# A change to a kernel

A Trainium2 kernel in raw Bass. Each change is traced through the code before it is run; then its result is given, and at the end why.

## The inputs

From the reference program:

~~~python
kernel_name = 'mk_adj_resnorm_d4_adj_r2_9172c1'
~~~

The reference program's inputs, by name, type and shape:

~~~text
x: float32 [4096, 128]
adj: float32 [4096, 4096]
L0_gnn_kernel: float32 [128, 128]
L0_gnn_bias: float32 [128]
L0_gnn_beta: float32 [4096]
L1_gnn_W1: float32 [128, 20]
L1_gnn_b1: float32 [20]
L1_gnn_W2: float32 [20, 20]
L1_gnn_b2: float32 [20]
L1_gnn_W3: float32 [20, 128]
L1_gnn_b3: float32 [128]
L2_gnn_W: float32 [128, 128]
L2_gnn_b: float32 [128]
L3_gnn_W_l: float32 [128, 128]
L3_gnn_W_r: float32 [128, 128]
L3_gnn_W_h: float32 [128, 128]
L3_gnn_W_g: float32 [128, 128]
L3_gnn_gamma: float32 [1]
~~~

## The kernel

This version passes the check below. Parts that the changes do not touch are left out, as marked.

~~~python
from contextlib import ExitStack
import numpy as np
import concourse.bass as bass
from concourse import mybir
F32 = mybir.dt.float32
F32R = mybir.dt.float32r
ALU = mybir.AluOpType
ACT = mybir.ActivationFunctionType
AX_X = mybir.AxisListType.X
P = 128
N = 4096
D = 128
H = 20
NB = N // P
CB = 4
CW = CB * P
NC = NB // CB
GB = 2
NG = NB // GB
RB = 4
NS = NG - RB // GB
# ... lines 22 to 32 stand in the diff
HL = 4
XP = 4
EPS = 1e-5
LAST_HALF = (2, 3)
SQRT_GUARD = 1e-8
QB = 2
QW = QB * P
NQ = NB // QB
NSTEP = NB // 2
# ... lines 42 to 48 stand in the diff
    "vw": (3,), "xfin": (5,), "mm1": range(6), "rr": (0,), "mm2": (1, 2), "tx": (0, 3), "mu": (0, 3),
}
def done(stage, s, c):
    return c + (1 + NC * sum(q < s for q in STAGES[stage]))
def build(nc, adj_s, adj_r, x_dram, beta_in, ident_in, comb_in, w, out):
    with ExitStack() as ctx:
        def sb(name, shape, dt=F32, on=ctx):
            return on.enter_context(nc.sbuf_tensor(name, shape, dt))
        def bank(name):
            return ctx.enter_context(nc.psum_tensor(name, [P, CW], F32))
# ... lines 59 to 65 stand in the diff
        w3 = sb("w3", [2 * H, D])
        w_l2 = sb("w_l2", [P, D])
        w_q, w_k, w_h, w_g = (sb(n, [P, D]) for n in ("w_q", "w_k", "w_h", "w_g"))
        bias0 = sb("bias0", [P, D])
        bias3, bias_l2 = sb("bias3", [1, D]), sb("bias_l2", [1, D])
        b1, b2 = sb("b1", [H, 1]), sb("b2", [H, 1])
# ... lines 72 to 78 stand in the diff
        ve, std, rstd, nmr = (sb(n, [P, CB]) for n in ("ve", "std", "rstd", "nmr"))
        mv_all = sb("mv_all", [P, NB * 2])
# ... lines 81 to 86 stand in the diff
        with ExitStack() as swp:
            resident = sb("resident", [P, NC * RW], F32, swp)
            raw = sb("raw", [P, RAW, TW], F32, swp)
            t_hi = sb("t_hi", [P, HL, TW], F32R, swp)
            t_lo = sb("t_lo", [P, HL, TW], F32R, swp)
            at = sb("at", [P, CW], F32, swp)
            xt = sb("xt", [P, CW], F32, swp)
            xb = sb("xb", [P, CW], F32, swp)
            xs = sb("xs", [P, CW], F32, swp)
            xn = sb("xn", [P, CW], F32, swp)
            bx = sb("bx", [P, CW], F32, swp)
            rsum = sb("rsum", [P, TW], F32, swp)
        with ExitStack() as att:
# ... lines 100 to 109 left out
            mx = [sb(f"mx{i}", [P, QB * NC], F32, att) for i in range(2)]
# ... lines 111 to 116 left out
            ve_a, std_a, rstd_a, nmr_a = (sb(n, [P, NB], F32, att) for n in ("ve_a", "std_a", "rstd_a", "nmr_a"))
        acc = [bank("acc0"), bank("acc1")]
        rs = [bank("rs0"), bank("rs1")]
        e0, e1, e2, e3 = (bank(f"e{i}") for i in range(4))
        def sem(name):
            return ctx.enter_context(nc.semaphore(name))
        past_wait = sem("past_wait")
# ... lines 124 to 130 stand in the diff
        S = {k: sem(f"s_{k}") for k in STAGES}
        (k_mm, k_hi_done, k_lo_done, q_mm, q_hi_done, q_lo_done, s_mm, s_copied, max_done, negmax,
         exped, t_mm, ph_done, pl_done, pv_mm, bt_done, oh_mm, ct_done, og_mm, lsum_done, lrec_done,
         lg_done, o1_done, o2_done, sa_done, ga_done, mva_done, fin_ve, fin_std, fin_rc, fin_nmr,
         fin_x, fin_xa) = (sem(n) for n in (
# ... lines 136 to 138 left out
        def cols(t, c, width=CW):
            return t[:, c * width:(c + 1) * width] if isinstance(c, int) else t[:, bass.ds(c * width, width)]
        def blocks(ap, n=CB):
            return ap.rearrange("p (b f) -> p b f", b=n)
        def spread(ap, n=CB, width=D):
# ... lines 144 to 151 stand in the diff
                    step(s, i * 2 + 2, 0)
                    step(s, i * 2 + 3, 1)
        def tile_blocks(s, g):
            return GB - 1 if s in LAST_HALF and g == NS - 1 else GB
        def first(c):
            return isinstance(c, int) and c == 0
        def before(s, c):
            return (s - 1, NC - 1) if first(c) else (s, c - 1)
        def tile_no(s, c, g):
            return c * NS + (NC * NS * s + g)
        def landed(s, c, g):
            per = (NS - 1 - g % RAW) // RAW + 1
            return c * (16 * per) + 16 * (per * NC * s + g // RAW + 1)
        def wait_slot(sp, s, c, g):
            if g >= RAW:
                qs, qc, qg = s, c, g - RAW
# ... lines 168 to 178 stand in the diff
            return t[:, g * GB * D:(g + 1) * GB * D]
        def block_of(t, b):
            return t[:, b * D:(b + 1) * D]
        def pairs(eng, pair):
            pair(0, 0, True, False)
            pair(1, 1, False, False)
            with eng.Fori(0, (NQ - 4) // 2) as i:
# ... lines 186 to 192 left out
        LN_PARTS = ((0, NB - 2 * QB), (NB - 2 * QB, NB))
# ... lines 194 to 205 left out
                  (gamma, w["L3_gnn_gamma"].partition_broadcast(P)), (beta, beta_in)]
        n_const = 16 * len(consts)
        def kept_block(c):
            return cols(kept_part, c)
# ... lines 210 to 216 stand in the diff
            elif s in (1, 2, 3):
                eng.wait_ge(S["uw"], done("uw", s - 1, g * GB // CB))
            elif s == 4:
                eng.wait_ge(S["vw"], done("vw", 3, g * GB // CB))
            else:
                eng.wait_ge(S["xw"], done("xw", 4, g * GB // CB))
        block = ctx.enter_context(nc.Block())
        @block.sync
        def _(sp):
            def tile(c, g):
                return rows(adj_s, c * NS + g)
            def rows(t, n):
                return t[n] if isinstance(n, int) else t[bass.ds(n, 1)].rearrange("a p n -> (a p) n")
            def step(s, c, par):
                for g in range(NS):
# ... lines 232 to 240 stand in the diff
                        if not first(c):
                            sp.wait_ge(res_in, c * 16)
                        sp.dma_start(cols(resident, c, RW), rows(adj_r, c)).then_inc(res_in, 16)
                    if not (s == 0 and first(c) and g < RAW):
# ... lines 245 to 251 stand in the diff
                else:
                    sp.wait_ge(fin_x, sum(not r[2] for r in RESULT[:n]) + 1)
                sp.dma_start(out[:, a * D:b * D], v[:, a * D:b * D]).then_inc(out_done, 16)
            sp.wait_ge(out_done, 16 * len(RESULT))
        @block.gpsimd
# ... lines 257 to 264 stand in the diff
                        pool.wait_ge(S["resid"], done("resid", 4, NC - 1))
                    else:
                        pool.wait_ge(S["xfin"], done("xfin", 5, c) - 1)
                        pool.wait_ge(S["mm1"], done("mm1", 5, c) - 1)
                    pool.wait_ge(S["xw"], done("xw", 4, NC - 1))
                else:
                    if not (s == 0 and first(c)):
                        pool.wait_ge(S["resid"], done("resid", s, c) - 1)
                        pool.wait_ge(S["xw"], done("xw", s, c) - 1)
                alone(pool)
                if s == 0:
                    nc.gpsimd.tensor_tensor(blocks(xb[:, :]), blocks(cols(x, c)), over_blocks(bias0[:, :]),
                                            ALU.add).then_inc(S["xb"], 1)
                else:
                    nc.gpsimd.tensor_copy(xb[:, :], cols(x, c)).then_inc(S["xb"], 1)
            def step(s, c, par):
                has_before = not (s == 0 and first(c))
                ps, pc = before(s, c)
                if has_before and ps in STAGES["xb"]:
                    keep_old_x(ps, pc)
                if s == 0:
                    if not first(c):
                        pool.wait_ge(pe_acc, c)
                        alone(pool)
                    nc.gpsimd.tensor_tensor(blocks(bx[:, :]), blocks(cols(x, c)), spread(cols(beta, c, CB)),
                                            ALU.mult).then_inc(S["bx"], 1)
                if has_before and ps in STAGES["xw"]:
                    pool.wait_ge(S["norm"], done("norm", ps, pc))
                    alone(pool)
                    nc.gpsimd.tensor_copy(cols(x, pc), xn[:, :]).then_inc(S["xw"], 1)
            chunks(pool, step)
            keep_old_x(5, NC - 1)
# ... lines 297 to 303 stand in the diff
            def evacuate(s, c, par):
                act.wait_ge(pe_acc, c + (NC * s + 1))
                if not (s == 0 and first(c)):
# ... lines 307 to 314 stand in the diff
                    nc.scalar.activation(sq[:, :], e1[:, 0:CB], ACT.Sqrt).then_inc(S["sq"], 1)
                elif s in (1, 2):
                    act.wait_ge(S["mm1"], done("mm1", s, c))
                    nc.scalar.activation(xt[0:H, :], e2[0:H, :], ACT.Relu,
                                         bias=(b1 if s == 1 else b2)[:, 0:1]).then_inc(S["h1"], 1)
                elif s == 5:
                    act.wait_ge(S["mm1"], done("mm1", s, c))
                    nc.scalar.activation(cols(v, c), e2[:, :], ACT.Copy).then_inc(S["ht"], 1)
# ... lines 323 to 326 left out
            def normalise(s, c):
                if s in STAGES["norm"]:
                    act.wait_ge(S["rstd"], done("rstd", s, c))
                    if not (s == 0 and first(c)):
                        act.wait_ge(S["xw"], done("xw", s, c) - 1)
                    for b in range(CB):
                        i = nc.scalar.activation(block_of(xn, b), block_of(xs, b), ACT.Identity,
                                                 bias=nmr[:, b:b + 1], scale=rstd[:, b:b + 1])
                    i.then_inc(S["norm"], 1)
            def transposed(s, c):
                if s in STAGES["xt"]:
                    act.wait_ge(S["tx"], done("tx", s, c))
                    if not (s == 0 and first(c)):
                        act.wait_ge(S["mu"], done("mu", s, c) - 1)
                    nc.scalar.activation(xt[:, :], e2[:, :], ACT.Copy).then_inc(S["xt"], 1)
            def next_h(s, c):
                if s in STAGES["uw"]:
                    if s == 0:
                        act.wait_ge(S["mu"], done("mu", s, c))
                        if first(c):
# ... lines 347 to 349 left out
                    nc.scalar.activation(blocks(cols(v, c))[:, :, 0:H],
                                         e3[:, 0:CB * H].rearrange("p (b h) -> p b h", b=CB),
                                         ACT.Copy).then_inc(S["uw"], 1)
            def step(s, c, par):
# ... lines 354 to 367 stand in the diff
                        if g == 2:
                            evacuate(ps, pc, 1 - par)
                        if g == 4:
                            second(ps, pc)
                        if g == 8:
                            deviation(ps, pc)
                        if g == 10:
                            normalise(ps, pc)
                        if g == 12:
                            transposed(ps, pc)
                if has_before:
                    next_h(ps, pc)
            chunks(act, step)
            for g in range(NS, NG):
                stationary_hi(5, g)
            evacuate(5, NC - 1, 1)
            second(5, NC - 1)
            def keys_hi(c):
                act.wait_ge(k_mm, c + 1)
                nc.scalar.activation(cols(k_hi, c), (acc[0], e3)[c % 2][:, :], ACT.Copy).then_inc(k_hi_done, 1)
            def query_hi(q, par):
                act.wait_ge(q_mm, q + 1)
                nc.scalar.activation(q_hi[:, par, :], e0[:, QW:2 * QW], ACT.Copy).then_inc(q_hi_done, 1)
            def exponent(q, par, j, rb):
                if j == 0 and rb == 0 and not (isinstance(q, int) and q < 2):
# ... lines 393 to 395 left out
                part = pb[par][:, rb, j * EW:(j + 1) * EW]
                nc.scalar.activation(part, part, ACT.Exp, bias=nm[par][:, rb:rb + 1],
                                     accum_out=ls[par][:, rb * EQ + j:rb * EQ + j + 1]).then_inc(exped, 1)
            def pair(q, par, is_first, is_last):
                for k in range(NSTEP):
# ... lines 401 to 403 left out
                    nc.scalar.activation(p_hi[:, k % 2, :], (e2, e3)[k % 2][:, :], ACT.Copy).then_inc(ph_done, 1)
# ... lines 405 to 412 left out
                    if not is_first and k == 3:
                        act.wait_ge(pv_mm, q * NSTEP)
                        if not (isinstance(q, int) and q < 2):
                            act.wait_ge(oh_mm, q - 1)
                        nc.scalar.activation(bt[:, :], acc[1 - par][:, 0:QW], ACT.Copy).then_inc(bt_done, 1)
                    if not is_first and k == 7:
                        act.wait_ge(oh_mm, q)
                        nc.scalar.activation(ct[:, :], e0[:, 0:QW], ACT.Copy).then_inc(ct_done, 1)
                    if not is_last and k == 11 and not (isinstance(q, int) and q + 2 >= NQ):
                        query_hi(q + 2, par)
            def last_deviation(part):
                a, b = LN_PARTS[part]
                act.wait_ge(fin_ve, part + 1)
                nc.scalar.activation(std_a[:, a:b], ve_a[:, a:b], ACT.Sqrt).then_inc(fin_std, 1)
            def last_norm(k):
                a, b = ACT_LN[k]
                act.wait_ge(fin_nmr, 1)
                for n in range(a, b):
                    i = nc.scalar.activation(block_of(v, n), block_of(x, n), ACT.Identity,
# ... lines 432 to 434 left out
            for c in range(NC):
# ... lines 436 to 443 left out
            nc.scalar.activation(bt[:, :], acc[1][:, 0:QW], ACT.Copy).then_inc(bt_done, 1)
            act.wait_ge(oh_mm, NQ)
            nc.scalar.activation(ct[:, :], e0[:, 0:QW], ACT.Copy).then_inc(ct_done, 1)
            last_deviation(1)
# ... lines 448 to 469 stand in the diff
                nc.vector.tensor_tensor(rsum[:, 0:CW], rsum[:, 0:CW], rsum[:, CW:2 * CW],
                                        ALU.add).then_inc(S["rr"], 1)
            def stationary_lo(s, g, n):
                dve.wait_ge(st_hi_done, n + 1)
                if s in NARROW:
                    hi, src = blocks(group(st_hi, g)), blocks(group(v, g))
                    nc.vector.tensor_tensor(hi[:, :, H:2 * H], src[:, :, 0:H], hi[:, :, 0:H].bitcast(F32),
                                            ALU.subtract).then_inc(st_lo_done, 1)
                else:
                    nc.vector.tensor_tensor(group(st_lo, g), group(source(s), g), group(st_hi, g).bitcast(F32),
                                            ALU.subtract).then_inc(st_lo_done, 1)
            def degrees(s, c):
                if first(c):
                    dve.wait_ge(const_in, n_const)
                dve.wait_ge(S["sq"], done("sq", s, c))
                nc.vector.tensor_tensor(deg[:, :], e1[:, 0:CB], cols(beta, c, CB), ALU.add).then_inc(S["deg"], 1)
                nc.vector.tensor_scalar(dg2[:, :], sq[:, :], SQRT_GUARD, None, ALU.add).then_inc(S["dg2"], 1)
# ... lines 487 to 489 left out
                nc.vector.reciprocal(cols(dinv, c, CB), dg2[:, :]).then_inc(S["dinv0"], 1)
            def residual_1(s, c):
                if s in STAGES["resid"]:
                    dve.wait_ge(S["mm1"], done("mm1", s, c))
                    if not (s == 0 and first(c)):
# ... lines 495 to 500 left out
                    elif s == 3:
                        dve.wait_ge(S["xb"], done("xb", s, c))
                        nc.vector.scalar_tensor_tensor(out=xs[:, :], in0=e0[:, :], scalar=0.0, in1=xb[:, :],
                                                       op0=ALU.max, op1=ALU.add).then_inc(S["t1"], 1)
                    else:
                        nc.vector.tensor_tensor(blocks(xs[:, :]), blocks(e0[:, :]), spread(cols(dinv, c, CB)),
                                                ALU.mult).then_inc(S["t1"], 1)
            def residual_2(s, c):
                if s in STAGES["resid"]:
                    dve.wait_ge(S["t1"], done("t1", s, c))
                    if s == 3:
                        nc.vector.scalar_tensor_tensor(out=xs[:, :], in0=xs[:, :], scalar=0.0, in1=xb[:, :],
                                                       op0=ALU.max, op1=ALU.add).then_inc(S["resid"], 1)
                    else:
                        dve.wait_ge(S["xb"], done("xb", s, c))
                        nc.vector.tensor_tensor(xs[:, :], xs[:, :], xb[:, :], ALU.add).then_inc(S["resid"], 1)
                elif s == 5:
                    dve.wait_ge(S["mm1"], done("mm1", s, c))
                    dve.wait_ge(S["xb"], done("xb", s, c))
                    nc.vector.tensor_tensor(cols(x, c), e0[:, :], xb[:, :], ALU.add).then_inc(S["xfin"], 1)
            def statistics(s, c):
                if s in STAGES["bst"]:
                    dve.wait_ge(S["resid"], done("resid", s, c))
                    for b in range(CB):
                        i = nc.vector.bn_stats(stats[:, b, :], block_of(xs, b))
# ... lines 526 to 540 left out
            def laplacian_h(c):
                dve.wait_ge(S["mu"], done("mu", 3, c))
                nc.vector.tensor_tensor(blocks(cols(v, c)), blocks(e3[:, :]), spread(cols(dinv, c, CB)),
                                        ALU.mult).then_inc(S["vw"], 1)
            def step(s, c, par):
# ... lines 546 to 561 stand in the diff
                        if s == 4 and first(c):
                            laplacian_h(NC - 2)
                    if has_before:
                        if g == 4:
                            residual_1(ps, pc)
                        if g == 5:
                            residual_2(ps, pc)
                        if g == 6:
                            statistics(ps, pc)
# ... lines 571 to 583 stand in the diff
                nc.vector.tensor_tensor(cols(k_lo, c), (acc[0], e3)[c % 2][:, :], cols(k_hi, c).bitcast(F32),
                                        ALU.subtract).then_inc(k_lo_done, 1)
            def query_lo(q, par):
                dve.wait_ge(q_hi_done, q + 1)
                nc.vector.tensor_tensor(q_lo[:, par, :], e0[:, QW:2 * QW], q_hi[:, par, :].bitcast(F32),
                                        ALU.subtract).then_inc(q_lo_done, 1)
            def scores(q, par, u):
                rb, j = divmod(u, NC)
                dve.wait_ge(s_mm, q * (QB * NC) + (u + 1))
                nc.vector.tensor_scalar(pb[par][:, rb, j * CW:(j + 1) * CW], rs[u % 2][:, :], 1.0, None, ALU.mult,
                                        ALU.max, accum_out=mx[par][:, u:u + 1]).then_inc(s_copied, 1)
                if j == NC - 1:
                    dve.wait_ge(s_copied, q * (QB * NC) + (u + 1))
                    nc.vector.reduce_max(mxr[:, rb:rb + 1], mx[par][:, rb * NC:(rb + 1) * NC],
# ... lines 598 to 609 left out
            def finish_add(q):
                dve.wait_ge(lg_done, q + 1)
                dve.wait_ge(og_mm, q + 1)
                nc.vector.tensor_tensor(blocks(o_s[:, :], QB), blocks(e1[:, 0:QW], QB), spread(lg[:, :], QB),
                                        ALU.mult).then_inc(o1_done, 1)
                dve.wait_ge(o1_done, q + 1)
                nc.vector.tensor_tensor(cols(x, q, QW), o_s[:, :], cols(x, q, QW), ALU.add).then_inc(o2_done, 1)
            def finish_stats(q):
                dve.wait_ge(o2_done, q + 1)
                for b in range(QB):
                    i = nc.vector.bn_stats(stats_a[:, b, :], cols(x, q * QB + b, D))
# ... lines 621 to 627 left out
                nc.vector.tensor_copy(cols(mv_all, q, 2 * QB), mv_a[:, :, :].rearrange("p b t -> p (b t)")).then_inc(
                    mva_done, 1)
            def pair(q, par, is_first, is_last):
                for k in range(NSTEP):
                    dve.wait_ge(ph_done, q * NSTEP + (k + 1))
                    nc.vector.tensor_tensor(p_lo[:, k % 2, :], (e2, e3)[k % 2][:, :],
                                            p_hi[:, k % 2, :].bitcast(F32), ALU.subtract).then_inc(pl_done, 1)
# ... lines 635 to 649 left out
                    if not is_last and k == 11 and not (isinstance(q, int) and q + 2 >= NQ):
                        query_lo(q + 2, par)
            mva = mv_all[:, :].rearrange("p (b t) -> p b t", t=2)
            def last_variance(part):
                a, b = LN_PARTS[part]
                dve.wait_ge(mva_done, b // QB)
                nc.vector.tensor_scalar(ve_a[:, a:b], mva[:, a:b, 1], EPS, None, ALU.add).then_inc(fin_ve, 1)
            def last_scales(part):
                a, b = LN_PARTS[part]
                dve.wait_ge(fin_std, part + 1)
                nc.vector.reciprocal(rstd_a[:, a:b], std_a[:, a:b]).then_inc(fin_rc, 1)
                dve.wait_ge(fin_rc, part + 1)
                nc.vector.scalar_tensor_tensor(out=nmr_a[:, a:b], in0=mva[:, a:b, 0], scalar=-1.0,
                                               in1=rstd_a[:, a:b], op0=ALU.mult, op1=ALU.mult).then_inc(fin_nmr, 1)
                dve.wait_ge(fin_nmr, part + 1)
            def last_norm(a, b):
                for n in range(a, b):
                    i = nc.vector.tensor_scalar(block_of(v, n), block_of(x, n), rstd_a[:, n:n + 1],
# ... lines 668 to 670 left out
            for c in range(NC):
# ... lines 672 to 676 left out
            for u in range(NC - 3, QB * NC):
# ... lines 678 to 680 left out
            finish_add(NQ - 1)
            finish_stats(NQ - 1)
            last_variance(1)
            last_scales(1)
# ... lines 685 to 701 stand in the diff
                    for b in range(CB):
                        mm(e0[:, b * D:(b + 1) * D], ones_f[0:1, :], bias3[:, :], start=True, stop=False)
                        i = mm(e0[:, b * D:(b + 1) * D], at[0:2 * H, b * P:(b + 1) * P], w3[:, :],
                               start=False, stop=True)
                else:
                    if s == 4:
                        pe.wait_ge(S["t1"], done("t1", 4, c) - 1)
                    elif first(c):
                        pe.wait_ge(S["t1"], done("t1", 4, NC - 1))
                    else:
                        pe.wait_ge(S["xfin"], done("xfin", 5, c) - 1)
                    for b in range(CB):
                        i = mm(e0[:, b * D:(b + 1) * D], block_of(at, b), ident[:, :], is_transpose=True,
                               start=True, stop=True)
                    if s == 5:
                        if not first(c):
                            pe.wait_ge(S["ht"], done("ht", 5, c) - 1)
                        pe.wait_ge(S["xb"], done("xb", 5, c))
                        for b in range(CB):
                            i = mm(e2[:, b * D:(b + 1) * D], block_of(xb, b), ident[:, :], is_transpose=True,
                                   start=True, stop=True)
                i.then_inc(S["mm1"], 1)
            def epilogue_2(s, c):
                if s in (1, 2):
                    pe.wait_ge(S["h1"], done("h1", s, c))
                    pe.wait_ge(S["uw"], done("uw", s, c) - 1)
                    for b in range(CB):
                        i = mm(e3[:, b * H:(b + 1) * H], xt[0:H, b * P:(b + 1) * P],
                               w2[:, :] if s == 1 else ident[0:H, 0:H], start=True, stop=True)
                    i.then_inc(S["mm2"], 1)
            def epilogue_3(s, c):
                if s in (0, 3):
                    pe.wait_ge(S["norm"], done("norm", s, c))
                    for b in range(CB):
                        i = mm(e2[:, b * D:(b + 1) * D], block_of(xn, b), ident[:, :], is_transpose=True,
                               start=True, stop=True)
                    i.then_inc(S["tx"], 1)
            def epilogue_4(s, c):
                if s in (0, 3):
                    pe.wait_ge(S["xt"], done("xt", s, c))
                    if s == 0 and not first(c):
                        pe.wait_ge(S["uw"], done("uw", 0, c) - 1)
                    if s == 3:
                        if first(c):
                            pe.wait_ge(S["uw"], done("uw", 2, NC - 1))
                        else:
                            pe.wait_ge(S["vw"], done("vw", 3, c) - 1)
                    wide, rhs = (H, w1) if s == 0 else (D, w_l2)
                    for b in range(CB):
                        if s == 3:
                            mm(e3[:, b * D:(b + 1) * D], ones_f[0:1, :], bias_l2[:, :], start=True, stop=False)
                        i = mm(e3[:, b * wide:(b + 1) * wide], block_of(xt, b), rhs[:, :], start=(s == 0), stop=True)
                    i.then_inc(S["mu"], 1)
# ... lines 755 to 784 stand in the diff
                            epilogue_1(ps, pc, 1 - par)
                        if g == 5:
                            epilogue_2(ps, pc)
                        if g == 9:
                            epilogue_3(ps, pc)
                        if g == 11:
                            epilogue_4(ps, pc)
                    if s == 0 and g == 4:
                        if first(c):
                            pe.wait_ge(const_in, n_const)
# ... lines 795 to 803 stand in the diff
                        kept = range(RB)
                        wait_source(pe, s, NG - 1)
                    else:
                        kept = []
                    if tile_blocks(s, g) < GB:
                        if s == LAST_HALF[0]:
                            pe.wait_ge(kept_done, c + 1)
                        mm(a[:, :], block_of(st_hi, NS * GB - 1).bitcast(F32), kept_block(c), start=False, stop=False)
                    if s == 0 and len(kept) and kept[0] == 0:
                        pe.wait_ge(res_in, c * 16 + 16)
                    for j in kept:
                        i = mm(a[:, :], block_of(source(s), NS * GB + j), cols(resident, c * RB + j),
                               start=False, stop=(j == RB - 1))
                    if g == NS - 1:
                        i.then_inc(pe_acc, 1)
            chunks(pe, step)
            def keys(c):
                pe.wait_ge(S["ht"], done("ht", 5, c))
                if c == 0:
                    pe.wait_ge(S["at"], done("at", 5, NC - 2))
                elif c > 1:
                    pe.wait_ge(k_lo_done, c - 1)
                mm((acc[0], e3)[c % 2][:, :], w_k[:, :], cols(v, c), start=True, stop=True).then_inc(k_mm, 1)
            def query(q):
                if isinstance(q, int) and q == 0:
                    pe.wait_ge(S["xfin"], done("xfin", 5, NC - 1))
                elif isinstance(q, int) and q == 1:
                    pe.wait_ge(q_lo_done, 1)
                elif not (isinstance(q, int) and q == 2):
                    pe.wait_ge(ct_done, q - 2)
                mm(e0[:, QW:2 * QW], w_q[:, :], cols(v, q, QW), start=True, stop=True).then_inc(q_mm, 1)
            def scores(q, par, u):
                rb, j = divmod(u, NC)
                if u == 0:
                    pe.wait_ge(q_lo_done, q + 1)
                if not (isinstance(q, int) and q == 0 and u < 2):
                    pe.wait_ge(s_copied, q * (QB * NC) + (u - 1))
                if isinstance(q, int) and q == 0:
# ... lines 842 to 846 left out
                mm(rs[u % 2][:, :], ql, kh, start=False, stop=True).then_inc(s_mm, 1)
# ... lines 848 to 859 left out
            def out_h(q):
                pe.wait_ge(bt_done, q + 1)
                mm(e0[:, 0:QW], w_h[:, :], bt[:, :], start=True, stop=True).then_inc(oh_mm, 1)
            def out_g(q):
# ... lines 864 to 866 left out
                for b in range(QB):
                    i = mm(e1[:, b * D:(b + 1) * D], block_of(ct, b), w_g[:, :], start=True, stop=True)
                i.then_inc(og_mm, 1)
            def pair(q, par, is_first, is_last):
                for k in range(NSTEP):
# ... lines 872 to 876 left out
                    for u in range(2):
                        for rb in range(QB):
                            col = (2 * k + u) * P
                            i = mm(e[:, u * QW + rb * P:u * QW + (rb + 1) * P], pb[par][:, rb, col:col + P],
# ... lines 881 to 893 left out
                    if not is_last and k == 10 and not (isinstance(q, int) and q + 2 >= NQ):
                        query(q + 2)
            for c in range(NC):
                keys(c)
                if c == 1:
                    epilogue_1(5, NC - 1, 1)
                if c in (2, 4):
                    query(c // 2 - 1)
                if c > 2:
# ... lines 903 to 909 stand in the diff
            out_g(NQ - 1)
INPUTS = ["beta", "L0_gnn_kernel", "L0_gnn_bias", "L1_gnn_W1", "L1_gnn_b1", "L1_gnn_W2", "L1_gnn_b2", "L1_gnn_W3",
          "L1_gnn_b3", "L2_gnn_W", "L2_gnn_b", "L3_gnn_W_l", "L3_gnn_W_r", "L3_gnn_W_h", "L3_gnn_W_g",
          "L3_gnn_gamma"]
def kernel(**inputs):
# ... lines 915 to 917 left out
    adj = np.asarray(inputs["adj"]).reshape(P, NC, CB, P, NB)
    streamed = adj[..., :NS * GB].reshape(P, NC, CB, P, NS, GB).transpose(1, 4, 3, 5, 2, 0)
    kept = adj[..., NS * GB:].transpose(1, 3, 4, 2, 0)
    arrays = {
        "adj_s": np.ascontiguousarray(streamed).reshape(NC * NS, P, TW),
        "adj_r": np.ascontiguousarray(kept).reshape(NC, P, RW),
        "x": np.ascontiguousarray(inputs["x"]).reshape(P, NB * D),
        "beta": np.ascontiguousarray(inputs["L0_gnn_beta"]).reshape(P, NB),
# ... lines 926 to 931 left out
    out = nc.dram_tensor("out", (P, NB * D), F32, kind="ExternalOutput").ap()
    build(nc, aps["adj_s"], aps["adj_r"], aps["x"], aps["beta"], aps["ident"], aps["comb"], aps, out)
    r = run_bass_kernel_spmd(nc, [{f"in_{k}": a for k, a in arrays.items()}], core_ids=[0])
    return np.asarray(r.results[0]["out"]).reshape(N, D)
~~~

## The check

Each version is built for the chip and then run in the instruction-level simulator with its race detector on. The run must end, and the outputs must be finite and agree with the reference within bounds. A version can fail by a data race, a semaphore race, a deadlock, NaN or inf, wrong values, a read of memory that it has not written, or a refusal by the build. The simulator fills memory that was never written with NaN and refuses most reads of bytes that still belong to an earlier tile. The race detector takes semaphore waits and drains, with what follows from them, as order. Queue order serves between TensorE's matmuls and transposes, except in the row-tile case below; on another engine it does not order a compute instruction's write after an earlier compute instruction's read, whatever the distance. It also counts as data races, when nothing orders them, two engines on one PSUM bank and 32-partition quadrant, reads included; two matmuls from different row tiles of one tiling mode into one bank and quadrant; and two Pool instructions in which different Q7 cores both read or both write the same 16 partitions, the cores being counted from each operand's start partition. A wait on an engine's compute instruction covers its earlier compute instructions. Most reads of SBUF or PSUM bytes last written under another tensor's name are refused, padding included.

## Change 1, to the kernel above

~~~diff
--- before.py
+++ after.py
@@ -22,11 +22,7 @@
 TW = GB * CW
 NSWEEP = 6
 NARROW = (1, 2, 3)
-FIRST_SUMMED = 0
-ADDS = ((1, 1), (2, 2), (3, 3), (6, "res0"), (8, 8), (9, 9), (10, 10), (11, 11), (12, "res1"))
-SUMMED = (FIRST_SUMMED,) + tuple(t for _, t in ADDS if isinstance(t, int))
-NSUM = len(ADDS)
-FIRST_ONES = min(g for g in range(NS) if g not in SUMMED)
+NSUM = NS - 1 + RB // GB
 KEPT_AFTER = (3, 6, 9, NS - 1)
 RW = RB * CW
 RAW = 8
@@ -42,7 +38,7 @@
 EQ = 4
 EW = N // EQ
 STAGES = {
-    "xb": (0, 3, 4, 5), "bx": (0,), "xw": (0, 3, 4), "at": range(6), "rs": (0,), "sq": (0,),
+    "xb": (0, 3, 4, 5), "bx": (0,), "xw": (0, 3, 4), "at": range(6), "sq": (0,),
     "h1": (1, 2), "dinv0": (0,), "deg": (0,), "inv": (0,), "dg2": (0,), "t1": (0, 3, 4),
     "resid": (0, 3, 4), "bst": (0, 3, 4), "agg": (0, 3, 4), "var": (0, 3, 4), "std": (0, 3, 4),
     "rc": (0, 3, 4), "rstd": (0, 3, 4), "norm": (0, 3, 4), "xt": (0, 3), "ht": (5,), "uw": (0, 1, 2),
@@ -59,7 +55,6 @@
         ident = sb("ident", [P, P])
         comb = sb("comb", [2 * H, P])
         ones_f = sb("ones_f", [P, P])
-        ones_r = sb("ones_r", [P, P], F32R)
         k0 = sb("k0", [P, D])
         w1 = sb("w1", [P, H])
         w2 = sb("w2", [H, H])
@@ -72,7 +67,6 @@
         gamma = sb("gamma", [P, 1])
         beta = sb("beta", [P, NB])
         dinv = sb("dinv", [P, NB])
-        rs_row = sb("rs_row", [1, CW])
         sq, deg, inv, dg2 = (sb(n, [P, CB]) for n in ("sq", "deg", "inv", "dg2"))
         stats = sb("stats", [P, CB, 6])
         mv = sb("mv", [P, CB, 2])
@@ -81,6 +75,8 @@
         x = sb("x", [P, NB * D])
         v = sb("v", [P, NB * D])
         st_hi = sb("st_hi", [P, NB * D], F32R)
+        with ExitStack() as early:
+            x0 = sb("x0", [P, NB * D], F32, early)
         with ExitStack() as narrow:
             kept_part = sb("kept_part", [P, NC * CW], F32, narrow)
         st_lo = sb("st_lo", [P, NB * D], F32R)
@@ -124,7 +120,7 @@
         const_in, memset_done, out_done = sem("const_in"), sem("memset_done"), sem("out_done")
         x_in = [sem(f"x_in{i}") for i in range(XP)]
         raw_in = [sem(f"raw_in{i}") for i in range(RAW)]
-        res_in = sem("res_in")
+        res_in, x_all = sem("res_in"), sem("x_all")
         hi_done, lo_done, pe_tile, pe_acc, sum_done = sem("hi_done"), sem("lo_done"), sem("pe_tile"), sem("pe_acc"), sem("sum_done")
         st_hi_done, st_lo_done = sem("st_hi_done"), sem("st_lo_done")
         kept_done = sem("kept_done")
@@ -144,8 +140,12 @@
             return ap.unsqueeze(2).broadcast_to([P, n, width])
         def over_blocks(ap, n=CB):
             return ap.unsqueeze(1).broadcast_to([P, n, D])
-        def chunks(eng, step):
+        def chunks(eng, step, flat=()):
             for s in range(NSWEEP):
+                if s in flat:
+                    for c in range(NC):
+                        step(s, c, c % 2)
+                    continue
                 step(s, 0, 0)
                 step(s, 1, 1)
                 with eng.Fori(0, (NC - 2) // 2) as i:
@@ -168,11 +168,11 @@
             else:
                 qs, qc = before(s, c)
                 qg = g + (NS - 1 - g) // RAW * RAW
-            if qs == 0 and qg in SUMMED:
-                n = [t for _, t in ADDS].index(qg or ADDS[0][1])
-                sp.wait_ge(sum_done, qc * NSUM + (n + 1))
+            if qs == 0:
+                sp.wait_ge(sum_done, qc * NSUM + max(qg, 1))
+                sp.wait_ge(pe_tile, tile_no(0, qc, qg) + 1)
             else:
-                sp.wait_ge(lo_done, tile_no(qs, qc, qg) + 1)
+                sp.wait_ge(lo_done, tile_no(qs - 1, qc, qg) + 1)
                 if qs == LAST_HALF[0] - 1 and qg == NS - 1:
                     sp.wait_ge(kept_done, qc + 1)
         def group(t, g):
@@ -210,7 +210,7 @@
         def alone(eng):
             eng.sem_inc(past_wait, 1)
         def source(s):
-            return x if s in (0, 5) else v
+            return x0 if s == 0 else x if s == 5 else v
         def wait_source(eng, s, g):
             if s == 0:
                 eng.wait_ge(x_in[g * XP // NG], 16)
@@ -232,9 +232,10 @@
                     if s == 0 and first(c):
                         if g % 2 == 0 and g < 2 * XP:
                             part = g // 2
-                            sp.dma_start(cols(x, part, NB * D // XP),
+                            sp.dma_start(cols(x0, part, NB * D // XP),
                                          cols(x_dram, part, NB * D // XP)).then_inc(x_in[part], 16)
                         if g == 6:
+                            sp.dma_start(x[:, :], x_dram[:, :]).then_inc(x_all, 16)
                             for dst, src in consts:
                                 sp.dma_start(dst[:, :], src).then_inc(const_in, 16)
                     if s == 0 and g == (7 if first(c) else 0):
@@ -245,7 +246,7 @@
                         wait_slot(sp, s, c, g)
                     n = tile_blocks(s, g) * CW
                     sp.dma_start(raw[:, g % RAW, :n], tile(c, g)[:, :n]).then_inc(raw_in[g % RAW], 16)
-            chunks(sp, step)
+            chunks(sp, step, flat=(0,))
             for n, (a, b, by_act) in enumerate(RESULT):
                 if by_act:
                     sp.wait_ge(fin_xa, sum(r[2] for r in RESULT[:n]) + 1)
@@ -257,8 +258,7 @@
         def _(pool):
             nc.gpsimd.memset(v[:], 0.0).then_inc(memset_done, 1)
             pool.wait_ge(const_in, n_const)
-            for part in x_in:
-                pool.wait_ge(part, 16)
+            pool.wait_ge(x_all, 16)
             def keep_old_x(s, c):
                 if s == 5:
                     if first(c):
@@ -297,7 +297,7 @@
         @block.scalar
         def _(act):
             def stationary_hi(s, g):
-                if s > 0 and g < NS:
+                if s > 1 and g < NS:
                     act.wait_ge(pe_tile, tile_no(s - 1, NC - 1, g) + 1)
                 wait_source(act, s, g)
                 nc.scalar.activation(group(st_hi, g), group(source(s), g), ACT.Copy).then_inc(st_hi_done, 1)
@@ -307,8 +307,6 @@
                     act.wait_ge(S["mm1"], done("mm1", s, c) - 1)
                 rows = slice(0, 2 * H if s in NARROW else P)
                 nc.scalar.activation(at[rows, :], acc[par][rows, :], ACT.Copy).then_inc(S["at"], 1)
-                if s == 0:
-                    nc.scalar.activation(rs_row[:, :], rs[par][0:1, :], ACT.Copy).then_inc(S["rs"], 1)
             def second(s, c):
                 if s == 0:
                     act.wait_ge(S["mm1"], done("mm1", s, c))
@@ -354,14 +352,15 @@
                 has_before = not (s == 0 and first(c))
                 ps, pc = before(s, c)
                 for g in range(NS):
-                    if first(c):
-                        stationary_hi(s, g)
-                    act.wait_ge(raw_in[g % RAW], landed(s, c, g))
-                    if not (s == 0 and first(c) and g < HL):
-                        act.wait_ge(pe_tile, tile_no(s, c, g) - (HL - 1))
-                    n = tile_blocks(s, g) * CW
-                    nc.scalar.activation(t_hi[:, (par * NS + g) % HL, :n], raw[:, g % RAW, :n],
-                                         ACT.Copy).then_inc(hi_done, 1)
+                    if s > 0:
+                        if first(c):
+                            stationary_hi(s, g)
+                        act.wait_ge(raw_in[g % RAW], landed(s, c, g))
+                        if not (s == 1 and first(c) and g < HL):
+                            act.wait_ge(pe_tile, tile_no(s, c, g) - (HL - 1))
+                        n = tile_blocks(s, g) * CW
+                        nc.scalar.activation(t_hi[:, (par * NS + g) % HL, :n], raw[:, g % RAW, :n],
+                                             ACT.Copy).then_inc(hi_done, 1)
                     if s == LAST_HALF[0] - 1 and g == NS - 1:
                         nc.scalar.activation(kept_block(c), raw[:, g % RAW, CW:], ACT.Copy).then_inc(kept_done, 1)
                     if has_before:
@@ -448,22 +447,23 @@
         @block.vector
         def _(dve):
             nc.vector.memset(ones_f[:, :], 1.0).then_inc(memset_done, 1)
-            nc.vector.memset(ones_r[:, :].bitcast(F32), 1.0).then_inc(memset_done, 1)
             def row_sum(c, n):
+                if n < NS - 1:
+                    dve.wait_ge(raw_in[(n + 1) % RAW], landed(0, c, n + 1))
                 if n == 0:
+                    dve.wait_ge(raw_in[0], landed(0, c, 0))
                     if not first(c):
                         dve.wait_ge(S["rr"], done("rr", 0, c) - 1)
-                        dve.wait_ge(pe_acc, c)
+                        dve.wait_ge(S["mm1"], done("mm1", 0, c) - 1)
                     nc.vector.tensor_tensor(rsum[:, :], raw[:, 0, :], raw[:, 1, :], ALU.add).then_inc(sum_done, 1)
                 else:
                     dve.wait_ge(sum_done, c * NSUM + n)
-                    tile = ADDS[n][1]
-                    if isinstance(tile, int):
-                        other = raw[:, tile % RAW, :]
+                    if n < NS - 1:
+                        other = raw[:, (n + 1) % RAW, :]
                     else:
-                        if tile == "res0":
+                        if n == NS - 1:
                             dve.wait_ge(res_in, c * 16 + 16)
-                        other = cols(resident, c * (RB // GB) + int(tile[3]), TW)
+                        other = cols(resident, c * (RB // GB) + (n - NS + 1), TW)
                     nc.vector.tensor_tensor(rsum[:, :], rsum[:, :], other, ALU.add).then_inc(sum_done, 1)
             def fold(c):
                 dve.wait_ge(sum_done, c * NSUM + NSUM)
@@ -546,16 +546,17 @@
                 has_before = not (s == 0 and first(c))
                 ps, pc = before(s, c)
                 for g in range(NS):
-                    if first(c):
-                        stationary_lo(s, g, NS * s + g)
-                    dve.wait_ge(hi_done, tile_no(s, c, g) + 1)
-                    n = tile_blocks(s, g) * CW
-                    nc.vector.tensor_tensor(t_lo[:, (par * NS + g) % HL, :n], raw[:, g % RAW, :n],
-                                            t_hi[:, (par * NS + g) % HL, :n].bitcast(F32),
-                                            ALU.subtract).then_inc(lo_done, 1)
-                    for n, (after, _) in enumerate(ADDS):
-                        if s == 0 and after == g:
-                            row_sum(c, n)
+                    if s == 0:
+                        if g > 0:
+                            row_sum(c, g - 1)
+                    else:
+                        if first(c):
+                            stationary_lo(s, g, NS * (s - 1) + g)
+                        dve.wait_ge(hi_done, tile_no(s - 1, c, g) + 1)
+                        n = tile_blocks(s, g) * CW
+                        nc.vector.tensor_tensor(t_lo[:, (par * NS + g) % HL, :n], raw[:, g % RAW, :n],
+                                                t_hi[:, (par * NS + g) % HL, :n].bitcast(F32),
+                                                ALU.subtract).then_inc(lo_done, 1)
                     if g == 1:
                         if s == 3 and not (isinstance(c, int) and c < 2):
                             laplacian_h(c - 2)
@@ -571,13 +572,15 @@
                         if g == 8:
                             scales(ps, pc)
                 if s == 0:
+                    for n in range(NS - 1, NSUM):
+                        row_sum(c, n)
                     fold(c)
                 if s == 4 and first(c):
                     laplacian_h(NC - 1)
             chunks(dve, step)
             for g in range(NS, NG):
-                stationary_lo(5, g, NSWEEP * NS + g - NS)
-            dve.wait_ge(st_lo_done, NSWEEP * NS + NG - NS)
+                stationary_lo(5, g, NS * (NSWEEP - 1) + g - NS)
+            dve.wait_ge(st_lo_done, NS * (NSWEEP - 1) + NG - NS)
             residual_2(5, NC - 1)
             def keys_lo(c):
                 dve.wait_ge(k_hi_done, c + 1)
@@ -685,17 +688,16 @@
             last_norm(*LN_PARTS[1])
         @block.tensor
         def _(pe):
-            pe.wait_ge(memset_done, 3)
+            pe.wait_ge(memset_done, 2)
             mm = nc.tensor.matmul
             def epilogue_1(s, c, par):
                 pe.wait_ge(S["at"], done("at", s, c))
                 if s == 0:
-                    pe.wait_ge(S["rs"], done("rs", s, c))
+                    pe.wait_ge(S["rr"], done("rr", 0, c))
                     for b in range(CB):
                         mm(e0[:, b * D:(b + 1) * D], block_of(at, b), k0[:, :], start=True, stop=True)
                     for b in range(CB):
-                        i = mm(e1[:, b:b + 1], rs_row[0:1, b * P:(b + 1) * P], ones_f[0:1, 0:1],
-                               start=True, stop=True)
+                        i = mm(e1[:, b:b + 1], block_of(rsum, b), ones_f[:, 0:1], start=True, stop=True)
                 elif s in (1, 2):
                     i = mm(e2[:, :], comb[:, :], at[0:2 * H, :], start=True, stop=True)
                 elif s == 3:
@@ -755,30 +757,31 @@
             def step(s, c, par):
                 has_before = not (s == 0 and first(c))
                 ps, pc = before(s, c)
-                a, r = acc[par], rs[par]
+                a = acc[par]
                 if not (s == 0 and isinstance(c, int) and c < 2):
                     pe.wait_ge(S["at"], done("at", s, c) - 2)
+                for g in range(NS):
                     if s == 0:
-                        pe.wait_ge(S["rs"], done("rs", s, c) - 2)
-                for g in range(NS):
-                    hi, lo = t_hi[:, (par * NS + g) % HL, :], t_lo[:, (par * NS + g) % HL, :]
-                    ones_too = s == 0 and g not in SUMMED
-                    if first(c):
-                        pe.wait_ge(st_lo_done, NS * s + g + 1)
-                    pe.wait_ge(hi_done, tile_no(s, c, g) + 1)
-                    for j in range(tile_blocks(s, g)):
-                        b, m = g * GB + j, slice(j * CW, (j + 1) * CW)
-                        mm(a[:, :], block_of(st_hi, b), hi[:, m], start=(b == 0), stop=False)
-                        if s not in NARROW:
-                            mm(a[:, :], block_of(st_lo, b), hi[:, m], start=False, stop=False)
-                        if ones_too:
-                            mm(r[:, :], ones_r[:, :], hi[:, m], start=(g == FIRST_ONES and j == 0), stop=False)
-                    pe.wait_ge(lo_done, tile_no(s, c, g) + 1)
-                    for j in range(tile_blocks(s, g)):
-                        b, m = g * GB + j, slice(j * CW, (j + 1) * CW)
-                        if ones_too:
-                            mm(r[:, :], ones_r[:, :], lo[:, m], start=False, stop=False)
-                        i = mm(a[:, :], block_of(st_hi, b), lo[:, m], start=False, stop=False)
+                        if first(c):
+                            pe.wait_ge(x_in[g * XP // NG], 16)
+                        pe.wait_ge(raw_in[g % RAW], landed(s, c, g))
+                        for j in range(GB):
+                            i = mm(a[:, :], block_of(x0, g * GB + j), raw[:, g % RAW, j * CW:(j + 1) * CW],
+                                   start=(g == 0 and j == 0), stop=False)
+                    else:
+                        hi, lo = t_hi[:, (par * NS + g) % HL, :], t_lo[:, (par * NS + g) % HL, :]
+                        if first(c):
+                            pe.wait_ge(st_lo_done, NS * (s - 1) + g + 1)
+                        pe.wait_ge(hi_done, tile_no(s - 1, c, g) + 1)
+                        for j in range(tile_blocks(s, g)):
+                            b, m = g * GB + j, slice(j * CW, (j + 1) * CW)
+                            mm(a[:, :], block_of(st_hi, b), hi[:, m], start=(b == 0), stop=False)
+                            if s not in NARROW:
+                                mm(a[:, :], block_of(st_lo, b), hi[:, m], start=False, stop=False)
+                        pe.wait_ge(lo_done, tile_no(s - 1, c, g) + 1)
+                        for j in range(tile_blocks(s, g)):
+                            b, m = g * GB + j, slice(j * CW, (j + 1) * CW)
+                            i = mm(a[:, :], block_of(st_hi, b), lo[:, m], start=False, stop=False)
                     i.then_inc(pe_tile, 1)
                     if has_before:
                         if g == 1:
@@ -795,9 +798,6 @@
                         pe.wait_ge(S["bx"], done("bx", 0, c))
                         for b in range(CB):
                             mm(a[:, b * D:(b + 1) * D], block_of(bx, b), ident[:, :], start=False, stop=False)
-                    if s == 0 and g == NS - 1:
-                        pe.wait_ge(S["rr"], done("rr", 0, c))
-                        mm(r[:, :], ones_f[:, :], rsum[:, 0:CW], start=False, stop=True)
                     if g in KEPT_AFTER and not first(c):
                         kept = [KEPT_AFTER.index(g)]
                     elif g == NS - 1:
@@ -903,7 +903,7 @@
                     scores(0, 0, c - 3)
             for u in range(NC - 3, QB * NC):
                 scores(0, 0, u)
-            pe.wait_ge(st_lo_done, NSWEEP * NS + NG - NS)
+            pe.wait_ge(st_lo_done, NS * (NSWEEP - 1) + NG - NS)
             pairs(pe, pair)
             weighted(NQ - 1, 1, NSTEP - 1)
             out_h(NQ - 1)
~~~

### Trace

1. The diff in order.
 - Constants: SUMMED/ADDS go; `NSUM = NS - 1 + RB // GB` = 13+2 = 15. STAGES loses "rs".
 - SBUF: `ones_r` and `rs_row` go; `x0` (4096 fp32, 16384 bytes per partition) joins in a scope closed at once, before `kept_part` and `st_lo`.
 - Semaphore `x_all` is new; `chunks` gains `flat`.
 - `wait_slot`: sweep 0 waits on sum_done and pe_tile, later sweeps on lo_done shifted one sweep.
 - `source(0)` becomes x0. SP loads x0 in four parts, then x whole with x_all; Pool waits x_all.
 - ACT: no st_hi, t_hi or rs_row in sweep 0; counts shift.
 - DVE: 15 sums per chunk from raw/resident; no t_lo in sweep 0.
 - PE: memset_done 2; sweep 0 multiplies x0 by raw in fp32; degrees come from rsum into e1; the rs matmuls go.

2. Space and aliasing. `early` closes before `kept_part` is placed, so x0, kept_part (8*512*4 = 16384 bytes) and st_lo (16384) share bytes; nothing grows, and 512+2048 bytes go. Does kept_part overwrite x0 while PE still reads it? The first write is ACT's `kept_block(c)` at s=1, c=0, g=13. At g=2 of that step ACT ran `evacuate(0, 7)`, waiting pe_acc ≥ 8, raised by the last resident matmul of sweep 0. All x0 reads precede that on PE. st_lo is first written in sweep 4, since sweeps 1 to 3 are NARROW and write only st_hi. Groups 0..13 then cover kept blocks 0..6, read by PE in sweep 3 before chunk 7; `stationary_hi(4,g)` waits for tile (3,7,g). Block 7 lies under groups 14 and 15, written after sweep 5. Each name is written before its own reads.

3. x0 and x arrival. PE in c=0 waits `x_in[g * XP // NG]`: g=0..3 gives part 0, which holds blocks 0..7; g=12,13 gives part 3, blocks 24..31, which covers the resident blocks 28..31. Later chunks inherit it. x is read first by Pool (`bx`), after const_in and x_all ≥ 16. Its later writers are Pool's xw and later DVE, behind that wait. x0 and raw are F32 in SBUF, K=128, M=128, N=512, output one 2 KiB bank: legal.

4. Raw slots. NS=14, RAW=8. For tile (0,0,8): qg=0, waits sum_done ≥ 1 and pe_tile ≥ 1. Add n=0 reads slots 0 and 1, so 1 is right for tile 0. For tile (0,3,0): qc=2, qg=8, sum_done ≥ 2*15+8=38; add n=7 reads tile 8 and is number 38. pe_tile ≥ 2*14+8+1=37, right. Tile (0,3,6): qg=6, sum_done ≥ 36. Tile (1,0,5): qc=7, qg=13, sum_done ≥ 118; add n=12 is 7*15+13=118. In sweep 1, g=8: lo_done ≥ tile_no(0,0,0)+1 = 1, and sweep 0 adds nothing to lo_done. Tile (2,0,5): lo_done ≥ 7*14+13+1=112, plus kept_done ≥ 8. These agree.

5. Can raw_in waits be met by a wrong DMA? The next DMA on a slot waits for both readers, DVE through sum_done and PE through pe_tile, each issued after its own raw_in wait. So only one DMA per semaphore is in flight. The Trainium skill's DMA page warns about two DMAs sharing one semaphore; here that case does not arise. landed(0,c,8) = 32c+32 and landed(0,c,0) = 32c+16; slots 6 and 7 give 16c+16.

6. Sums. DVE at g=1..13 runs n=0..12, covering tiles 0..13; then n=13,14 take resident halves 2c and 2c+1 after res_in ≥ 16c+16. fold waits 15c+15. Each in-place add waits for the previous. Add n=0 of chunk c waits rr ≥ c (fold's read) and mm1 ≥ c, raised by the last e1 matmul, the last reader of rsum. PE's `block_of(rsum, b)` as stationary against `ones_f[:, 0:1]` gives [128,1] column sums, each adjacency row counted once. rr ≥ c+1 is waited first.

7. Is there a cycle? DVE (0,c) n=0 needs mm1(c-1), which PE issues after tiles 0 and 1 of chunk c. For their slots, those DMAs need only chunk c-1's tiles 8 and 9. ACT has no tile waits in sweep 0. PE at g=4 needs bx(c): Pool waits pe_acc ≥ c and older resid/xw. PE at g=9 needs norm, thus DVE's scales at g=8; DVE by then needs tile 8, whose slot needs PE tile 0 and sum 1. PE at g=11 needs xt from ACT after tx. No loop closes. SP issues consts and x at g=6 of c=0, before any slot wait.

8. PSUM banks. Was the removed rs wait guarding acc, e0 or e1? PE still waits `S["at"]` minus 2 for acc. Rewriting e1 for chunk c waits at(c); ACT issued that after its earlier work, which followed mu(c-1), itself behind norm, rstd and DVE's degree reads. DVE's deg reads e1 after sq, so ACT and DVE do not meet there. The rs banks lie unused until the scores. Starts in e1 clear bits, not data, so the four columns survive. In acc, only g=0, j=0 starts; the bx and resident matmuls add. pe_acc rides on the last resident matmul, and kept is nonempty at g=13.

9. Shifted counts. stationary_hi first runs at s=1, n=0; stationary_lo uses 14*(s-1)+g. After sweep 5 both stand at 70; the tail uses n=70,71 and waits 72 on DVE and PE. t_hi: at s=1, c=0, g=4 ACT waits pe_tile ≥ 116-3 = 113, tile (1,0,0) finished; g<4 has no earlier reader. Chunk offset 14 mod 4 matches par, and 112 mod 4 = 0 at sweep borders. v in sweep 1 is read by ACT after uw, which followed mu from PE, which had waited memset_done ≥ 2; exactly two increments exist (v, ones_f). This also orders the v memset before uw.

10. DVE and ACT lost hi_done and tile waits in sweep 0. xs: DVE rewrites it after mm1(c), behind at(c), which completes after ACT's normalise(c-1). xb, bx and xt keep their own waits. xw writes x(c-1) after norm, behind xb and pe_acc, so Pool's reads are finished. SP running flat while others loop gives identical chunk order and counts.

11. Some lines around `next_h` (347 to 349) and in the attention part are left out. A leftover wait for memset_done 3 or use of ones_r there cannot be checked, and no printed line shows one.

12. The forecast is a pass. The riskiest new access is x0 sharing bytes with kept_part, closed by `act.wait_ge(pe_acc, c + (NC * s + 1))` in evacuate(0, 7); next comes rsum's reuse, closed by the mm1 wait in row_sum.

Verdict before the run: it passes the check (chance of passing: 87 in 100).

### Result

The version passed the check. It also gave the right result on a Trainium2 chip.

## Why change 1 passed

A near version failed with a data race:

~~~text
RaceCondition: Single-core race (core 0)
READ(x) without proper synchronization with prior op WRITE(x) which is Pool instruction #10, but this READ is only synchronized with Pool instructions through #9.
Prior Instruction I-2176 :  PL TensorCopy out=[dt.float32@x_set:[[4096, 128], [1, 512]]] in=[dt.float32@xn_set:[[512, 128], [1, 512]]]  update:S[s_xw]++1
Current Instruction I-7626 :  PE Matmult wait:S[raw_in0]>=R[PE_tmp_7623] out=[dt.float32@acc0_set:[[512, 128], [1, 512]]] in=[dt.float32@raw_set:[[8192, 128], [1, 512]], dt.float32@x_set:[[4096, 128], [1, 128]]] start_tensor_calc=True stop_tensor_calc=False tile_size=(128, 128) tile_position=(0, 0) 
~~~

From that version to this one (the hunks that bear on the fault; 2 others are left out):

~~~diff
--- before.py
+++ after.py
@@ -76,4 +76,6 @@
         v = sb("v", [P, NB * D])
         st_hi = sb("st_hi", [P, NB * D], F32R)
+        with ExitStack() as early:
+            x0 = sb("x0", [P, NB * D], F32, early)
         with ExitStack() as narrow:
             kept_part = sb("kept_part", [P, NC * CW], F32, narrow)
@@ -209,5 +211,5 @@
             eng.sem_inc(past_wait, 1)
         def source(s):
-            return x if s in (0, 5) else v
+            return x0 if s == 0 else x if s == 5 else v
         def wait_source(eng, s, g):
             if s == 0:
@@ -231,7 +233,8 @@
                         if g % 2 == 0 and g < 2 * XP:
                             part = g // 2
-                            sp.dma_start(cols(x, part, NB * D // XP),
+                            sp.dma_start(cols(x0, part, NB * D // XP),
                                          cols(x_dram, part, NB * D // XP)).then_inc(x_in[part], 16)
                         if g == 6:
+                            sp.dma_start(x[:, :], x_dram[:, :]).then_inc(x_all, 16)
                             for dst, src in consts:
                                 sp.dma_start(dst[:, :], src).then_inc(const_in, 16)
@@ -765,5 +767,5 @@
                         pe.wait_ge(raw_in[g % RAW], landed(s, c, g))
                         for j in range(GB):
-                            i = mm(a[:, :], block_of(x, g * GB + j), raw[:, g % RAW, j * CW:(j + 1) * CW],
+                            i = mm(a[:, :], block_of(x0, g * GB + j), raw[:, g % RAW, j * CW:(j + 1) * CW],
                                    start=(g == 0 and j == 0), stop=False)
                     else:
~~~

The easiest break is sweep 0's stationary operand. PE now multiplies straight from memory in all eight chunks, while Pool runs `nc.gpsimd.tensor_copy(cols(x, pc), xn[:, :])` once each chunk is normalised. The old kernel streamed groups 0 to 13 from `st_hi` and `st_lo`, filled during the first chunk. Its PE read x directly only for blocks 28 to 31, which Pool overwrites after chunk 7's `pe_acc`.

Here `block_of(x0, g * GB + j)` and `return x0 if s == 0` keep the stationary operand of every sweep-0 adjacency matmul on bytes Pool never writes. x has its own load, guarded by `pool.wait_ge(x_all, 16)`.

The near version read `block_of(x, ...)`. Its message pairs I-2176, Pool's copy from xn to x with `S[s_xw]++1`, with I-7626, a PE matmul reading x and raw. The latter has `start_tensor_calc=True`, so by the code it reads block 0. The writer is likely chunk 0's xw, as offsets are not printed. PE was ordered only through Pool instruction #9. A wait for xw alone would not help: later chunks need the original x (not run). The deciding rule comes from the message and the check: a read needs order with the prior write. That x must stay unchanged comes from the code.

The x0 bytes are reused by `kept_part` only after `evacuate` waits for `pe_acc` to reach 8.

The trace in hindsight. The forecast was right, but the central risk was only half closed. Step 3 placed x0's loads and named Pool's xw as a later writer of x. Step 10 checked that write only against Pool's own reads. No step said that PE's later chunks must not read x after xw, which is x0's purpose. Step 2 soundly closed the new sharing with `kept_part`. The recounted values hold: 38 and 37 for tile (0,3,0), 118 for tile (1,0,5), 112 in sweep 2, 72 at the tail. Step 11 rested on left-out lines; the pass settles its doubt about a leftover `ones_r` or a memset count of 3.

To carry over. When a change drops a converted copy and lets an engine read the source buffer directly, check every in-place writer of that source against the last read of the whole sweep. If a private copy replaces it, check also what later shares the copy's bytes.
